# A change to a kernel

A Trainium2 kernel in raw Bass. Each change is traced through the code before it is run; then its result is given, and at the end why.

## The inputs

From the reference program:

~~~python
kernel_name = 'mk_dlrm_tower_d1_rec_r8_f4e223'
~~~

The reference program's inputs, by name, type and shape:

~~~text
r_dense_features: float32 [512, 128]
ids: int32 [512, 26]
tbl_0: float32 [1000, 128]
tbl_1: float32 [1250, 128]
tbl_2: float32 [1000, 128]
tbl_3: float32 [125000, 128]
tbl_4: float32 [1000, 128]
tbl_5: float32 [12500, 128]
tbl_6: float32 [1000, 128]
tbl_7: float32 [1000, 128]
tbl_8: float32 [1000, 128]
tbl_9: float32 [1000, 128]
tbl_10: float32 [1250, 128]
tbl_11: float32 [1000, 128]
tbl_12: float32 [1000, 128]
tbl_13: float32 [1250, 128]
tbl_14: float32 [1000, 128]
tbl_15: float32 [12500, 128]
tbl_16: float32 [12500, 128]
tbl_17: float32 [1250, 128]
tbl_18: float32 [12500, 128]
tbl_19: float32 [1000, 128]
tbl_20: float32 [1250, 128]
tbl_21: float32 [1250, 128]
tbl_22: float32 [1250, 128]
tbl_23: float32 [1250, 128]
tbl_24: float32 [1000, 128]
tbl_25: float32 [12500, 128]
W_top1: float32 [607, 512]
b_top1: float32 [512]
W_top2: float32 [512, 256]
b_top2: float32 [256]
W_top3: float32 [256, 1]
~~~

## The kernel

This version passes the check below.

~~~python
from contextlib import ExitStack
import concourse.bass as bass
from concourse import mybir
F32 = mybir.dt.float32
F32R = mybir.dt.float32r
I16 = mybir.dt.int16
I32 = mybir.dt.int32
U32 = mybir.dt.uint32
ALU = mybir.AluOpType
ACT = mybir.ActivationFunctionType
P = 128
HOT = (0, 2, 4, 6, 7, 8, 9, 11, 12, 14, 19, 24)
FULL, SHORT = 104, 13
APART = 7
def diagonal_at(row, chunk, n):
    if row < FULL:
        return APART * row + 1 + chunk
    i = row - FULL
    return (n + 1) * i + (APART, APART + SHORT * (n + 1), 2 * APART)[chunk]
def cold_fields(F):
    return [f for f in range(F) if f not in HOT]
def dlrm_tower(nc, ids, hot_ids, dense, hot_tables, tables, w1_in, w2_in, vec_in, scratch, out):
    B, F = ids.shape
    D = dense.shape[0]
    N = F + 1
    T = B // P
    COLD = cold_fields(F)
    S = len(HOT)
    C = -(-tables[HOT[0]].shape[0] // P)
    H1, H2 = w1_in.shape[2], w2_in.shape[2]
    O1, O2 = H1 // P, H2 // P
    Q = 4
    G = P // Q
    NQ = N * Q
    R = FULL + SHORT
    assert D == P and T == 4 and N == 27 and H1 == B and O2 == 2
    assert S % 2 == 0 and all(-(-tables[f].shape[0] // P) == C for f in HOT)
    SPLITS = 4
    groups = [COLD[i:i + 4] for i in range(0, len(COLD), 4)]
    NG = len(groups)
    TABLES = 5
    RINGS = 3
    GANGS = 4
    SPAN = G // GANGS
    REPACKS = 4
    PAIRS = S // 2
    WHOLE = PAIRS - 2
    MIDDLE = B // 2
    halved = [(p, h) for h in (0, 1) for p in range(WHOLE, PAIRS)]
    picks = [(2 * p + i, c, None) for p in range(WHOLE) for c in range(C) for i in (0, 1)]
    picks += [(2 * p + i, c, h) for p, h in halved for c in range(C) for i in (0, 1)]
    used_at = {u: n + 1 for n, u in enumerate(picks)}
    in_rounds = [(2 * p, None) for p in range(WHOLE)] + [(2 * p, h) for p, h in halved]
    made = [(s, c, h) for s, h in in_rounds for c in range(C - (1 if s else 2))]
    made_at = {u: n + 1 for n, u in enumerate(made)}
    by_act = [(s, c, h) for s, h in in_rounds for c in range(C - (1 if s else 2), C)]
    act_at = {u: n + 1 for n, u in enumerate(by_act)}
    kept = [(s, None) for s in range(2 * WHOLE)] + [(2 * p + i, h) for p, h in halved for i in (0, 1)]
    kept_at = {u: n + 1 for n, u in enumerate(kept)}
    BEHIND = {(1, 3): 0, (1, 7): 1, (2, 7): 2, (3, 3): 3, (3, 7): 4, (4, 3): 5, (4, 7): 6, (5, 7): 7}
    EARLY = len(BEHIND)
    assert list(BEHIND.values()) == list(range(EARLY)) and EARLY == 2 * NG and PAIRS == 6 and S % SPLITS == 0
    PARTS = [4, 4] + [2] * (S - 2)
    lows = [(s, i) for i in range(4) for s in (0, 1)]
    lows += [(2 * p + s, i) for p in range(1, PAIRS) for i in range(2) for s in (0, 1)]
    low_at = {u: n + 1 for n, u in enumerate(lows)}
    LOW_BEHIND = {0: (0, 0, 2, 2, 3, 4, 5, 5)}
    LOW_BEHIND.update({p: (0, 1, 3, 4) for p in range(1, WHOLE - 1)})
    LOW_BEHIND.update({WHOLE - 1: (0, 1, 3, 4, 5, 6), WHOLE: (1, 2), WHOLE + 1: (2, 3, 4, 5)})
    LEAD = 4
    HALVES = 2
    IN_HALVES = 4
    highs = [(s, i) for p in range(IN_HALVES // 2) for i in range(HALVES) for s in (2 * p, 2 * p + 1)]
    highs += [(s, None) for s in range(IN_HALVES, S)]
    hi_at = {u: n + 1 for n, u in enumerate(highs)}
    WARM = 12
    IDS_FIRST = (2, 4, S)
    AHEAD = 3
    with ExitStack() as ctx:
        def sb(name, shape, dt):
            return ctx.enter_context(nc.sbuf_tensor(name, shape, dt))
        def ps(name, shape, dt):
            return ctx.enter_context(nc.psum_tensor(name, shape, dt))
        def sem(name):
            return ctx.enter_context(nc.semaphore(name))
        ids_i = sb("ids_i", [P, T, F], I32)
        ids_bc = sb("ids_bc", [P, S, B], I16)
        ident = sb("ident", [P, P], F32)
        row_of = sb("row_of", [P, C], F32)
        row_of_i = sb("row_of_i", [P, C], I32)
        dense_t = sb("dense_t", [P, B], F32)
        rows = sb("rows", [P, RINGS, len(COLD), D], F32)
        table = sb("table", [P, TABLES, C, D], F32)
        table_hi = sb("table_hi", [P, SPLITS, C, D], F32R)
        table_lo = sb("table_lo", [P, SPLITS, C, D], F32R)
        one_hot = sb("one_hot", [P, C, 2, B], F32R)
        vecs_t = sb("vecs_t", [P, T, G, N, Q], F32)
        gram_s = sb("gram_s", [P, 2, N, G], F32)
        pairs = sb("pairs", [R, 2, Q, 3 * G], F32)
        w1 = sb("w1", [P, 5, H1], F32)
        w2 = sb("w2", [P, O1, H2], F32)
        vec = sb("vec", [P, O1 + 2 * O2], F32)
        h1 = sb("h1", [P, 2, O1, P], F32)
        square = h1[:].rearrange("p t o b -> p t (o b)")
        h2 = sb("h2", [P, 2, O2, P], F32)
        y = sb("y", [1, P, T], F32)
        first_ids = ids_bc[0:2, 0, :]
        first_ids_f = one_hot[0:2, C - 1, 0, :]
        chosen = one_hot[0:2, C - 1, 1, 0:2 * P].rearrange("k (s p) -> k s p", s=2)
        turned = [ps(f"turned{i}", [P, 4, P], F32) for i in range(2)]
        gram = [ps(f"gram{i}", [P, 4 * P], F32) for i in range(GANGS)]
        acc = [ps(f"acc{i}", [P, B], F32) for i in range(2)]
        ids_landed = sem("ids_landed")
        hot_ids_landed = [sem(f"hot_ids_landed{i}") for i in range(len(IDS_FIRST))]
        table_landed = [sem(f"table_landed{s}") for s in range(S)]
        half_landed = [sem(f"half_landed{s}") for s in range(2)]
        dense_landed = sem("dense_landed")
        w1_landed = sem("w1_landed")
        rest_landed = sem("rest_landed")
        group_landed = [[sem(f"group_landed{t}_{j}") for j in range(NG)] for t in range(T)]
        ident_zero = sem("ident_zero")
        chosen_ready = sem("chosen_ready")
        first_ids_ready = sem("first_ids_ready")
        ids_spread = sem("ids_spread")
        ids_kept_act = sem("ids_kept_act")
        ids_kept_dve = sem("ids_kept_dve")
        ident_ready = sem("ident_ready")
        iota_ready = sem("iota_ready")
        rows_ready = sem("rows_ready")
        tried = sem("tried")
        hi_ready = sem("hi_ready")
        lo_ready = sem("lo_ready")
        hot_dve = sem("hot_dve")
        hot_square = sem("hot_square")
        hot_act = sem("hot_act")
        hot_used = sem("hot_used")
        hot_kept = sem("hot_kept")
        dense_kept = sem("dense_kept")
        group_turned = sem("group_turned")
        group_kept_act = sem("group_kept_act")
        group_kept_dve = sem("group_kept_dve")
        gram_ready = sem("gram_ready")
        moved_act = sem("moved_act")
        moved_dve = sem("moved_dve")
        written = [sem(f"written{t}") for t in range(T)]
        repacked = [sem(f"repacked{t}") for t in range(T)]
        w1_ready = sem("w1_ready")
        acc_ready = sem("acc_ready")
        acc_kept = sem("acc_kept")
        out_written = sem("out_written")
        def one(t):
            return [("one", t, o) for o in range(O1)]
        def rest(t):
            return [("two", t, 0), ("two", t, 1), ("three", t, 0)]
        work = []
        for k in range(0, 2 * GANGS, 2):
            work += [("pick", k // GANGS, 2 * (k % GANGS) + n) for n in range(4)]
            work += [("gram", k // GANGS, k % GANGS), ("gram", k // GANGS, k % GANGS + 1)]
        work += [("turn", 2, 0), ("turn", 2, 1), ("one", 0, 0), ("turn", 2, 2), ("one", 0, 1), ("turn", 2, 3), ("one", 0, 2)]
        work += [("gram", 2, 0), ("one", 0, 3), ("gram", 2, 1), ("two", 0, 0), ("gram", 2, 2), ("two", 0, 1), ("gram", 2, 3)]
        work += [("turn", 3, 0), ("three", 0, 0)] + one(1)
        work += [("turn", 3, 1), ("two", 1, 0), ("turn", 3, 2), ("two", 1, 1), ("turn", 3, 3), ("three", 1, 0)]
        work += [("gram", 3, 0), ("gram", 3, 1), ("one", 2, 0), ("gram", 3, 2), ("gram", 3, 3)] + one(2)[1:]
        work += [("dense", T - 1, o) for o in range(O1)] + rest(2)[:2] + one(3)[:1] + rest(2)[2:] + one(3)[1:] + rest(3)
        layers = [u for u in work if u[0] in ("one", "two", "three")]
        acc_number = {u: n for n, u in enumerate(layers)}
        in_turn = [u for u in layers if u[:2] != ("one", T - 1)]
        follows = {u: in_turn[n - 2] for n, u in enumerate(in_turn) if n >= 2}
        def layer_bank(kind, t, o):
            if (kind, t) == ("one", T - 1):
                return turned[o][:].rearrange("d k b -> d (k b)")[:, 0:P] if o < 2 else gram[o - 2][:, 0:P]
            return acc[in_turn.index((kind, t, o)) % 2][:, 0:P]
        def hot_bank(s, h):
            bank = turned[s % 2][:].rearrange("d k b -> d (k b)") if s // 2 % 2 == 0 else acc[s % 2][:]
            return bank if h is None else bank[:, 0:MIDDLE]
        def hot_columns(s, h):
            return slice(0, B) if h is None else slice(MIDDLE * (s // 2 % 2), MIDDLE * (s // 2 % 2) + MIDDLE)
        def hot_samples(h):
            return slice(0, B) if h is None else slice(MIDDLE * h, MIDDLE * (h + 1))
        def two_of_hots(s, c, h):
            return one_hot[:, c, :, hot_columns(s, h)]
        def one_of_hots(s, c, h):
            return one_hot[:, c, s % 2, hot_columns(s, h)]
        def place_before(s, h):
            if h is None:
                return (s - 2, None)
            return (s - 2 if s // 2 == WHOLE else s - 4, None) if h == 0 else (s, 0)
        def slots(t, first, count):
            return vecs_t[:, t, :, first:first + count, :].rearrange("d g n s -> d n g s")
        def group_bank(t, j):
            n = group_number(t, j)
            return gram[n % 4][:].rearrange("p (k b) -> p k b", k=4) if n < EARLY else turned[n % 2][:]
        def group_number(t, j):
            return NG * t + j
        def gram_bank(g):
            return gram[g % GANGS][:, 0:SPAN * N].rearrange("p (i m) -> p m i", m=N)
        def gram_place(g):
            t, k = divmod(g, GANGS)
            return gram_s[:, t % 2, :, SPAN * k:SPAN * k + SPAN]
        def load_hot_ids(queue, i):
            a, b = (0, *IDS_FIRST)[i:i + 2]
            src = hot_ids[a:b, :].rearrange("(o s) b -> o s b", o=1).to_broadcast([P, b - a, B])
            queue.dma_start(ids_bc[:, a:b, :], src).then_inc(hot_ids_landed[i], 16)
        def write(queue, t, samples):
            queue.wait_ge(moved_act, GANGS // 2 * (t + 1))
            queue.wait_ge(moved_dve, GANGS // 2 * (t + 1))
            for s in samples:
                queue.dma_start(scratch[t, s], gram_s[G * s:G * s + G, t % 2, :, :].rearrange("p m g -> p (m g)")
                                ).then_inc(written[t], 16)
        def every(t, apart, first, count, units):
            flat = scratch[t].rearrange("s n x -> s (n x)")[:, first * G:(first + apart * count) * G]
            return flat.rearrange("s (n x) -> n s x", n=count)[:, :, 0:units * G]
        def repack(queue, t, parts):
            queue.wait_ge(written[t], 16 * Q)
            if t >= 2:
                queue.wait_ge(acc_ready, acc_number["one", t - 2, O1 - 1] + 1)
            for part in parts:
                if part == 0:
                    to = pairs[0:FULL, t % 2, :, :]
                    src = every(t, APART, 1, FULL, 3)
                else:
                    c = part - 1
                    to = pairs[FULL:R, t % 2, :, c * G:c * G + G]
                    src = every(t, N + 1, diagonal_at(FULL, c, N), SHORT, 1)
                queue.dma_start(to, src).then_inc(repacked[t], 16)
        block = ctx.enter_context(nc.Block())
        @block.sync
        def _(sp):
            def load_table(s):
                if s >= TABLES:
                    sp.wait_ge(lo_ready, low_at[s - TABLES, PARTS[s - TABLES] - 1])
                sp.dma_start(table[:, s % TABLES, :, :],
                             hot_tables[:, s * C:(s + 1) * C, :]).then_inc(table_landed[s], 16)
            half = C // HALVES
            for s in (0, 1):
                sp.dma_start(table[:, s, 0:half, :], hot_tables[:, s * C:s * C + half, :]).then_inc(half_landed[s], 16)
            for s in (0, 1):
                sp.dma_start(table[:, s, half:C, :], hot_tables[:, s * C + half:s * C + C, :]).then_inc(table_landed[s], 16)
            for s in range(2, S):
                if s >= AHEAD:
                    sp.wait_ge(table_landed[s - AHEAD], 16)
                load_table(s)
                if s == 2:
                    load_hot_ids(sp, 1)
                if s == 3:
                    load_hot_ids(sp, 2)
                if s == 5:
                    sp.dma_start(dense_t[:], dense).then_inc(dense_landed, 16)
            sp.dma_start(w1[:], w1_in).then_inc(w1_landed, 16)
            sp.dma_start(w2[:], w2_in).then_inc(rest_landed, 16)
            sp.dma_start(vec[:], vec_in).then_inc(rest_landed, 16)
            for t in range(T):
                write(sp, t, (0, 1))
                repack(sp, t, (0, 1) if t == T - 1 else range(REPACKS))
            sp.wait_ge(acc_kept, len(layers))
            sp.dma_start(out.rearrange("(a b) o -> a (b o)", a=1),
                         y[:].rearrange("a p t -> a (p t)")).then_inc(out_written, 16)
            sp.wait_ge(out_written, 16)
        @block.gpsimd
        def _(pool):
            pool.memset(ident[:], 0.0).then_inc(ident_zero, 1)
            pool.iota(row_of_i[:], pattern=[[1, C]], base=0, channel_multiplier=C).then_inc(iota_ready, 1)
            pool.wait_ge(ident_zero, 1)
            pool.affine_select(out=ident[:], in_=ident[:], compare_op=ALU.not_equal, fill=1.0, base=0,
                               pattern=[[-1, P]], channel_multiplier=1).then_inc(ident_ready, 1)
            pool.wait_ge(ids_landed, 16)
            for t in range(T):
                for j, group in enumerate(groups):
                    if t >= RINGS:
                        pool.wait_ge(group_turned, group_number(t - RINGS, j) + 1)
                    for f in group:
                        pool.indirect_dma_start(
                            rows[:, t % RINGS, COLD.index(f), :], None, tables[f],
                            bass.IndirectOffsetOnAxis(ap=ids_i[:, t, f:f + 1].bitcast(U32), axis=0),
                        ).then_inc(group_landed[t][j], 16)
        @block.vector
        def _(dve):
            dve.wait_ge(iota_ready, 1)
            nc.vector.tensor_copy(row_of[:], row_of_i[:]).then_inc(rows_ready, 1)
            dve.wait_ge(rows_ready, 1)
            dve.wait_ge(ident_ready, 1)
            nc.vector.tensor_copy(chosen, ident[0:2, 0:2].rearrange("k (s o) -> k s o", o=1).to_broadcast([2, 2, P])
                                  ).then_inc(chosen_ready, 1)
            dve.wait_ge(hot_ids_landed[0], 16)
            nc.vector.tensor_copy(first_ids_f, first_ids).then_inc(first_ids_ready, 1)
            dve.wait_ge(ids_spread, 2)
            nc.vector.tensor_copy(ids_bc[:, 1, :], acc[1][:]).then_inc(ids_kept_dve, 1)
            def ids_there(s):
                if s == 0:
                    dve.wait_ge(ids_kept_act, 1)
                    dve.wait_ge(ids_kept_dve, 1)
                if s in IDS_FIRST:
                    dve.wait_ge(hot_ids_landed[(0, *IDS_FIRST).index(s)], 16)
            def one_hots_made(p, c, h):
                if p:
                    s, was = place_before(2 * p, h)
                    dve.wait_ge(hot_used, used_at[s + 1, c, was])
                nc.vector.tensor_scalar(two_of_hots(2 * p, c, h), ids_bc[:, 2 * p:2 * p + 2, hot_samples(h)], row_of[:, c:c + 1],
                                        None, ALU.is_equal).then_inc(hot_dve, 1)
            def low_part(s, i):
                if s < IN_HALVES:
                    dve.wait_ge(hi_ready, hi_at[s, i * HALVES // PARTS[s]])
                elif i == 0:
                    dve.wait_ge(hi_ready, hi_at[s, None])
                    if s >= SPLITS:
                        dve.wait_ge(hot_used, used_at[s - SPLITS, C - 1, None])
                cs = slice(i * C // PARTS[s], (i + 1) * C // PARTS[s])
                nc.vector.tensor_tensor(table_lo[:, s % SPLITS, cs, :], table[:, s % TABLES, cs, :],
                                        table_hi[:, s % SPLITS, cs, :], ALU.subtract).then_inc(lo_ready, 1)
            ahead = iter(lows)
            for p, h in [(p, None) for p in range(WHOLE)] + [(p, 0) for p in range(WHOLE, PAIRS)]:
                ids_there(2 * p)
                for c in range(C - 1):
                    if (2 * p, c, h) in made_at:
                        one_hots_made(p, c, h)
                    for _ in range(LOW_BEHIND[p].count(c)):
                        low_part(*next(ahead))
            def step_made(n):
                p, c = WHOLE + n // C, n % C
                if p < PAIRS and c < C - 1:
                    if n >= LEAD:
                        dve.wait_ge(hot_used, used_at[2 * (WHOLE + (n - LEAD) // C) + 1, (n - LEAD) % C, 1])
                    one_hots_made(p, c, 1)
            for n in range(LEAD):
                step_made(n)
            dve.wait_ge(w1_landed, 16)
            nc.vector.tensor_tensor(w1[:, 0, :], w1[:, 0, :], w1[:, 1, :], ALU.add).then_inc(w1_ready, 1)
            def layer_kept(kind, t, o):
                n = acc_number[kind, t, o]
                dve.wait_ge(acc_ready, n + 1)
                if n == 0:
                    dve.wait_ge(rest_landed, 32)
                if kind == "three":
                    last = nc.vector.tensor_copy(y[0:1, :, t].rearrange("a (g s) -> a s g", s=4),
                                                 layer_bank(kind, t, o)[0:1, :].rearrange("a (s g) -> a s g", s=4))
                else:
                    to, bias = (h1, o) if kind == "one" else (h2, O1 + o)
                    last = nc.vector.tensor_scalar(to[:, t % 2, o, :], layer_bank(kind, t, o), vec[:, bias:bias + 1], 0.0,
                                                   ALU.add, ALU.max)
                last.then_inc(acc_kept, 1)
            def group_kept(t, j):
                dve.wait_ge(group_turned, group_number(t, j) + 1)
                nc.vector.tensor_copy(slots(t, 1 + S + 4 * j, len(groups[j])),
                                      group_bank(t, j)[:, 0:len(groups[j]), :].rearrange("d n (g s) -> d n g s", s=Q)).then_inc(group_kept_dve, 1)
            def pairs_moved(t, k):
                g = GANGS * t + k
                dve.wait_ge(gram_ready, g + 1)
                if k == 1 and t >= 2:
                    dve.wait_ge(written[t - 2], 16 * Q)
                nc.vector.tensor_copy(gram_place(g), gram_bank(g)).then_inc(moved_dve, 1)
            for kind, t, i in work:
                if kind == "pick":
                    step_made(C * t + i + LEAD)
                elif kind == "turn":
                    group_kept(t, i)
                elif kind == "gram":
                    if i % 2:
                        pairs_moved(t, i)
                elif kind in ("one", "two", "three"):
                    layer_kept(kind, t, i)
        @block.scalar
        def _(act):
            act.dma_start(first_ids, hot_ids[0:2, :]).then_inc(hot_ids_landed[0], 16)
            act.dma_start(ids_i[:], ids.rearrange("(p t) f -> p t f", t=T)).then_inc(ids_landed, 16)
            act.wait_ge(ident_ready, 1)
            nc.scalar.activation(square[:, 0, 0:1], ident[:, 0:1], ACT.Square).then_inc(tried, 1)
            act.wait_ge(tried, 1)
            act.wait_ge(ids_spread, 1)
            nc.scalar.activation(ids_bc[:, 0, :], acc[0][:], ACT.Copy).then_inc(ids_kept_act, 1)
            def squared(s, h=None, c=C - 1):
                n = act_at[s, c, h]
                if n == 1:
                    act.wait_ge(rows_ready, 1)
                if n == 1:
                    act.wait_ge(ids_kept_act, 1)
                    act.wait_ge(ids_kept_dve, 1)
                if not h and s in IDS_FIRST:
                    act.wait_ge(hot_ids_landed[(0, *IDS_FIRST).index(s)], 16)
                if n > 1:
                    act.wait_ge(hot_act, n - 1)
                nc.scalar.activation(square[:, :, hot_columns(s, h)], ids_bc[:, s:s + 2, hot_samples(h)],
                                     ACT.Square, scale=-1.0, bias=row_of[:, c:c + 1]).then_inc(hot_square, 1)
            def hot_last(s, h=None, c=C - 1):
                act.wait_ge(hot_square, act_at[s, c, h])
                if s:
                    then, was = place_before(s, h)
                    act.wait_ge(hot_used, used_at[then + 1, c, was])
                nc.scalar.activation(two_of_hots(s, c, h), square[:, :, hot_columns(s, h)], ACT.Relu,
                                     scale=-1.0, bias=1.0).then_inc(hot_act, 1)
            def keep_hot(s, h=None):
                act.wait_ge(hot_used, used_at[s, C - 1, h])
                tiles = slice(0, T) if h is None else slice(T // 2 * h, T // 2 * (h + 1))
                nc.scalar.activation(vecs_t[:, tiles, :, 1 + s, :].rearrange("d t g s -> d (t g) s"),
                                     hot_bank(s, h).rearrange("d (x s) -> d x s", s=Q), ACT.Copy).then_inc(hot_kept, 1)
            def groups_kept(p):
                for at in BEHIND:
                    if at[0] == p:
                        group_kept(*divmod(BEHIND[at], NG))
            def group_kept(t, j):
                act.wait_ge(group_turned, group_number(t, j) + 1)
                nc.scalar.activation(slots(t, 1 + S + 4 * j, len(groups[j])),
                                     group_bank(t, j)[:, 0:len(groups[j]), :].rearrange("d n (g s) -> d n g s", s=Q), ACT.Copy).then_inc(group_kept_act, 1)
            def high_part(s):
                act.wait_ge(table_landed[s], 16)
                if s >= SPLITS:
                    act.wait_ge(hot_used, used_at[s - SPLITS, C - 1, None])
                nc.scalar.activation(table_hi[:, s % SPLITS, :, :], table[:, s % TABLES, :, :],
                                     ACT.Copy).then_inc(hi_ready, 1)
            half = C // HALVES
            for s in (0, 1):
                act.wait_ge(half_landed[s], 16)
                nc.scalar.activation(table_hi[:, s, 0:half, :], table[:, s, 0:half, :], ACT.Copy).then_inc(hi_ready, 1)
            for s in (0, 1):
                act.wait_ge(table_landed[s], 16)
                nc.scalar.activation(table_hi[:, s, half:C, :], table[:, s, half:C, :], ACT.Copy).then_inc(hi_ready, 1)
            squared(0, c=C - 2)
            hot_last(0, c=C - 2)
            squared(0)
            hot_last(0)
            for i in range(HALVES):
                for s in (2, 3):
                    act.wait_ge(table_landed[s], 16)
                    nc.scalar.activation(table_hi[:, s, i * half:(i + 1) * half, :], table[:, s, i * half:(i + 1) * half, :],
                                         ACT.Copy).then_inc(hi_ready, 1)
            squared(2)
            keep_hot(0)
            keep_hot(1)
            for p in range(1, WHOLE):
                high_part(2 * p + 2)
                if p > 1:
                    high_part(2 * p + 3)
                hot_last(2 * p)
                if p > 1:
                    keep_hot(2 * p - 2)
                    keep_hot(2 * p - 1)
                if p == 1:
                    high_part(5)
                    act.wait_ge(dense_landed, 16)
                    for t in range(T):
                        last = nc.scalar.activation(vecs_t[:, t, :, 0, :],
                                                    dense_t[:, t * P:t * P + P].rearrange("d (s g) -> d g s", s=Q), ACT.Copy)
                    last.then_inc(dense_kept, 1)
                squared(2 * p + 2, None if p + 1 < WHOLE else 0)
                groups_kept(p)
            hot_last(S - 4, 0)
            high_part(S - 2)
            high_part(S - 1)
            keep_hot(S - 6)
            keep_hot(S - 5)
            squared(S - 2, 0)
            groups_kept(PAIRS - 2)
            hot_last(S - 2, 0)
            keep_hot(S - 4, 0)
            keep_hot(S - 3, 0)
            squared(S - 4, 1)
            hot_last(S - 4, 1)
            squared(S - 2, 1)
            groups_kept(PAIRS - 1)
            keep_hot(S - 2, 0)
            keep_hot(S - 1, 0)
            hot_last(S - 2, 1)
            def pairs_moved(t, k):
                g = GANGS * t + k
                act.wait_ge(gram_ready, g + 1)
                if k == 0 and t >= 2:
                    act.wait_ge(written[t - 2], 16 * Q)
                nc.scalar.activation(gram_place(g), gram_bank(g), ACT.Copy).then_inc(moved_act, 1)
            for kind, t, i in work:
                if kind == "pick" and i == C - 1:
                    keep_hot(2 * (WHOLE + t), 1)
                    keep_hot(2 * (WHOLE + t) + 1, 1)
                if kind == "gram":
                    if i % 2 == 0:
                        pairs_moved(t, i)
                    if i == GANGS - 1:
                        write(act, t, (2, 3))
                        if t == T - 1:
                            repack(act, t, (2, 3))
        @block.tensor
        def _(pe):
            def turn(t, j):
                n = group_number(t, j)
                if 4 <= n < EARLY:
                    pe.wait_ge(group_kept_act, n - 3)
                if n >= EARLY:
                    if n < EARLY + 2:
                        pe.wait_ge(hot_kept, kept_at[S - 1, 1])
                    else:
                        pe.wait_ge(group_kept_dve, n - EARLY - 1)
                pe.wait_ge(group_landed[t][j], 16 * len(groups[j]))
                for i, f in enumerate(groups[j]):
                    last = nc.tensor.transpose(group_bank(t, j)[:, i, :], rows[:, t % RINGS, COLD.index(f), :], ident[:])
                last.then_inc(group_turned, 1)
            def hot(s, c, h):
                if c == 0 and s >= 4:
                    pe.wait_ge(hot_kept, kept_at[(s, 0) if h else (s - 4, None)])
                if s < IN_HALVES and c % (C // HALVES) == 0:
                    pe.wait_ge(hi_ready, hi_at[s, c * HALVES // C])
                elif c == 0 and not h and s >= IN_HALVES:
                    pe.wait_ge(hi_ready, hi_at[s, None])
                first = s // 2 * 2
                if (first, c, h) in act_at:
                    pe.wait_ge(hot_act, act_at[first, c, h])
                else:
                    pe.wait_ge(hot_dve, made_at[first, c, h])
                picked = one_of_hots(s, c, h)
                nc.tensor.matmul(hot_bank(s, h), table_hi[:, s % SPLITS, c, :], picked, start=(c == 0), stop=False)
                pe.wait_ge(lo_ready, low_at[s, c * PARTS[s] // C])
                nc.tensor.matmul(hot_bank(s, h), table_lo[:, s % SPLITS, c, :], picked,
                                 start=False, stop=(c == C - 1)).then_inc(hot_used, 1)
            def gram_products(t, k):
                g = GANGS * t + k
                if k == 0:
                    if t == 0:
                        pe.wait_ge(hot_kept, kept_at[S - 1, 0])
                        pe.wait_ge(dense_kept, 1)
                        pe.wait_ge(group_kept_act, EARLY)
                    if t >= 1:
                        pe.wait_ge(group_kept_dve, NG * (t + 1) - EARLY)
                if t:
                    pe.wait_ge(moved_dve if k % 2 else moved_act, GANGS // 2 * (t - 1) + k // 2 + 1)
                for i in range(SPAN):
                    for s in range(Q):
                        one = vecs_t[:, t, SPAN * k + i, :, s]
                        last = nc.tensor.matmul(gram[k][G * s:G * s + N, i * N:i * N + N], one, one,
                                                start=True, stop=True)
                last.then_inc(gram_ready, 1)
            def dense_part(t, o):
                if (t, o) == (0, 0):
                    pe.wait_ge(w1_ready, 1)
                if t == T - 1 and o >= 2:
                    pe.wait_ge(moved_dve if o % 2 else moved_act, GANGS // 2 * t + 1)
                nc.tensor.matmul(layer_bank("one", t, o), w1[:, 0, o * P:o * P + P], dense_t[:, t * P:t * P + P],
                                 start=True, stop=False)
            def layer(kind, t, o):
                oc = slice(o * P, o * P + P)
                bank = layer_bank(kind, t, o)
                if (kind, t, o) in in_turn[:2]:
                    pe.wait_ge(hot_kept, kept_at[S - 1, 1])
                if (kind, t, o) in follows:
                    pe.wait_ge(acc_kept, acc_number[follows[kind, t, o]] + 1)
                if kind == "one":
                    if t < T - 1:
                        dense_part(t, o)
                    if o == 0:
                        pe.wait_ge(repacked[t], 16 * REPACKS)
                    for c in range(3):
                        last = nc.tensor.matmul(bank, w1[0:R, 2 + c, oc],
                                                pairs[:, t % 2, :, c * G:c * G + G],
                                                start=False, stop=(c == 2))
                elif kind == "two":
                    if (t, o) == (0, 0):
                        pe.wait_ge(rest_landed, 32)
                    for c in range(O1):
                        if o == 0:
                            pe.wait_ge(acc_kept, acc_number["one", t, c] + 1)
                        last = nc.tensor.matmul(bank, w2[:, c, oc], h1[:, t % 2, c, :],
                                                start=(c == 0), stop=(c == O1 - 1))
                else:
                    for c in range(O2):
                        pe.wait_ge(acc_kept, acc_number["two", t, c] + 1)
                        last = nc.tensor.matmul(bank[0:1, :], vec[:, O1 + O2 + c:O1 + O2 + c + 1],
                                                h2[:, t % 2, c, :], start=(c == 0), stop=(c == O2 - 1))
                last.then_inc(acc_ready, 1)
            pe.wait_ge(ident_ready, 1)
            for _ in range(WARM // 3):
                nc.tensor.matmul(gram[0][:, 0:P], ident[:], ident[:], start=True, stop=True)
            pe.wait_ge(chosen_ready, 1)
            pe.wait_ge(first_ids_ready, 1)
            for s in (0, 1):
                nc.tensor.matmul(acc[s][:], chosen[:, s, :], first_ids_f, start=True, stop=True).then_inc(ids_spread, 1)
            for _ in range(WARM // 3):
                nc.tensor.matmul(gram[0][:, 0:P], ident[:], ident[:], start=True, stop=True)
            for s, c, h in picks:
                if h == 1:
                    break
                hot(s, c, h)
                if s % 2 and (s // 2, c) in BEHIND:
                    turn(*divmod(BEHIND[s // 2, c], NG))
            for kind, t, i in work:
                if kind == "pick":
                    hot(2 * (WHOLE + t), i, 1)
                    hot(2 * (WHOLE + t) + 1, i, 1)
                elif kind == "turn":
                    turn(t, i)
                elif kind == "gram":
                    gram_products(t, i)
                elif kind == "dense":
                    dense_part(t, i)
                elif kind in ("one", "two", "three"):
                    layer(kind, t, i)
def kernel(**inputs):
    import numpy as _np
    import concourse.bacc as _bacc
    from concourse import mybir as _mybir
    from concourse.bass_utils import run_bass_kernel_spmd as _run
    given = {name: _np.ascontiguousarray(value) for name, value in inputs.items()}
    ids = given["ids"]
    batch, fields = ids.shape
    n, tiles = fields + 1, batch // P
    dense = given["r_dense_features"]
    width = dense.shape[1]
    cold = cold_fields(fields)
    tables = [given[f"tbl_{f}"] for f in range(fields)]
    hot_ids = ids[:, list(HOT)].reshape(P, tiles, len(HOT)).transpose(2, 1, 0).reshape(len(HOT), batch)
    dense_t = dense.reshape(P // 4, 4, tiles, width).transpose(3, 2, 1, 0).reshape(width, batch)
    hot = []
    for f in HOT:
        rows, wide = tables[f].shape
        chunks = -(-rows // P)
        padded = _np.zeros((P * chunks, wide), tables[f].dtype)
        padded[:rows] = tables[f]
        hot.append(padded.reshape(P, chunks, wide))
    w_top1 = given["W_top1"]
    hidden = w_top1.shape[1]
    field_of = [0] + [f + 1 for f in HOT] + [f + 1 for f in cold]
    pair_at = {pair: i for i, pair in enumerate((i, j) for i in range(n) for j in range(i + 1, n))}
    w1 = _np.zeros((P, 5, hidden), w_top1.dtype)
    w1[:, 0] = w_top1[:width]
    w1[:, 1] = w_top1[-width:]
    for row in range(FULL + SHORT):
        for c in range(3):
            pair = tuple(sorted(field_of[i] for i in divmod(diagonal_at(row, c, n), n)))
            w1[row, 2 + c] = w_top1[width + pair_at[pair]]
    w2 = given["W_top2"].reshape(hidden // P, P, -1).transpose(1, 0, 2)
    vec = _np.concatenate([given[name].reshape(-1, P).T for name in ("b_top1", "b_top2", "W_top3")], axis=1)
    nc = _bacc.Bacc("TRN2", target_bir_lowering=False, num_devices=1)
    arrays, aps = {}, {}
    sent = {"ids": ids, "hot_ids": hot_ids.astype(_np.int16), "dense": dense_t, "hot": _np.concatenate(hot, axis=1),
            "W_top1": w1, "W_top2": w2, "vec": vec}
    sent.update({f"tbl_{f}": tables[f] for f in cold})
    for name, value in sent.items():
        a = _np.ascontiguousarray(value)
        arrays[f"in_{name}"] = a
        aps[name] = nc.dram_tensor(f"in_{name}", a.shape, _mybir.dt.from_np(a.dtype), kind="ExternalInput").ap()
    scratch = nc.dram_tensor("scratch", (tiles, 4, P // 4, n * P // 4), _mybir.dt.float32, kind="Internal").ap()
    out = nc.dram_tensor("out_y", (batch, 1), _mybir.dt.float32, kind="ExternalOutput").ap()
    dlrm_tower(nc, aps["ids"], aps["hot_ids"], aps["dense"], aps["hot"],
               [aps[f"tbl_{f}"] if f in cold else tables[f] for f in range(fields)],
               aps["W_top1"], aps["W_top2"], aps["vec"], scratch, out)
    r = _run(nc, [arrays], core_ids=[0])
    return r.results[0]["out_y"]
~~~

## The check

Each version is built for the chip and then run in the instruction-level simulator with its race detector on. The run must end, and the outputs must be finite and agree with the reference within bounds. A version can fail by a data race, a semaphore race, a deadlock, NaN or inf, wrong values, a read of memory that it has not written, or a refusal by the build. The simulator fills memory that was never written with NaN and refuses most reads of bytes that still belong to an earlier tile.

## Change 1, to the kernel above

~~~diff
--- before.py
+++ after.py
@@ -73,7 +73,7 @@
     highs = [(s, i) for p in range(IN_HALVES // 2) for i in range(HALVES) for s in (2 * p, 2 * p + 1)]
     highs += [(s, None) for s in range(IN_HALVES, S)]
     hi_at = {u: n + 1 for n, u in enumerate(highs)}
-    WARM = 12
+    WARM = (3, 4)
     IDS_FIRST = (2, 4, S)
     AHEAD = 3
     with ExitStack() as ctx:
@@ -103,10 +103,10 @@
         h1 = sb("h1", [P, 2, O1, P], F32)
         square = h1[:].rearrange("p t o b -> p t (o b)")
         h2 = sb("h2", [P, 2, O2, P], F32)
-        y = sb("y", [1, P, T], F32)
+        y = sb("y", [P, T], F32)
         first_ids = ids_bc[0:2, 0, :]
-        first_ids_f = one_hot[0:2, C - 1, 0, :]
-        chosen = one_hot[0:2, C - 1, 1, 0:2 * P].rearrange("k (s p) -> k s p", s=2)
+        first_ids_f = one_hot[:, C - 1, 0, :]
+        chosen = one_hot[:, C - 1, 1, 0:2 * P].rearrange("k (s p) -> k s p", s=2)
         turned = [ps(f"turned{i}", [P, 4, P], F32) for i in range(2)]
         gram = [ps(f"gram{i}", [P, 4 * P], F32) for i in range(GANGS)]
         acc = [ps(f"acc{i}", [P, B], F32) for i in range(2)]
@@ -120,6 +120,7 @@
         group_landed = [[sem(f"group_landed{t}_{j}") for j in range(NG)] for t in range(T)]
         ident_zero = sem("ident_zero")
         chosen_ready = sem("chosen_ready")
+        zeros_ready = sem("zeros_ready")
         first_ids_ready = sem("first_ids_ready")
         ids_spread = sem("ids_spread")
         ids_kept_act = sem("ids_kept_act")
@@ -159,8 +160,8 @@
         work += [("turn", 2, 0), ("turn", 2, 1), ("one", 0, 0), ("turn", 2, 2), ("one", 0, 1), ("turn", 2, 3), ("one", 0, 2)]
         work += [("gram", 2, 0), ("one", 0, 3), ("gram", 2, 1), ("two", 0, 0), ("gram", 2, 2), ("two", 0, 1), ("gram", 2, 3)]
         work += [("turn", 3, 0), ("three", 0, 0)] + one(1)
-        work += [("turn", 3, 1), ("two", 1, 0), ("turn", 3, 2), ("two", 1, 1), ("turn", 3, 3), ("three", 1, 0)]
-        work += [("gram", 3, 0), ("gram", 3, 1), ("one", 2, 0), ("gram", 3, 2), ("gram", 3, 3)] + one(2)[1:]
+        work += [("turn", 3, 1), ("two", 1, 0), ("turn", 3, 2), ("turn", 3, 3), ("two", 1, 1)]
+        work += [("gram", 3, 0), ("gram", 3, 1), ("three", 1, 0), ("gram", 3, 2), ("gram", 3, 3)] + one(2)
         work += [("dense", T - 1, o) for o in range(O1)] + rest(2)[:2] + one(3)[:1] + rest(2)[2:] + one(3)[1:] + rest(3)
         layers = [u for u in work if u[0] in ("one", "two", "three")]
         acc_number = {u: n for n, u in enumerate(layers)}
@@ -253,8 +254,7 @@
                 write(sp, t, (0, 1))
                 repack(sp, t, (0, 1) if t == T - 1 else range(REPACKS))
             sp.wait_ge(acc_kept, len(layers))
-            sp.dma_start(out.rearrange("(a b) o -> a (b o)", a=1),
-                         y[:].rearrange("a p t -> a (p t)")).then_inc(out_written, 16)
+            sp.dma_start(out, y[:]).then_inc(out_written, 16)
             sp.wait_ge(out_written, 16)
         @block.gpsimd
         def _(pool):
@@ -279,11 +279,13 @@
             nc.vector.tensor_copy(row_of[:], row_of_i[:]).then_inc(rows_ready, 1)
             dve.wait_ge(rows_ready, 1)
             dve.wait_ge(ident_ready, 1)
-            nc.vector.tensor_copy(chosen, ident[0:2, 0:2].rearrange("k (s o) -> k s o", o=1).to_broadcast([2, 2, P])
+            nc.vector.memset(first_ids_f.bitcast(F32), 0.0).then_inc(zeros_ready, 1)
+            nc.vector.tensor_copy(chosen, ident[:, 0:2].rearrange("k (s o) -> k s o", o=1).to_broadcast([P, 2, P])
                                   ).then_inc(chosen_ready, 1)
+            dve.wait_ge(zeros_ready, 1)
             dve.wait_ge(hot_ids_landed[0], 16)
-            nc.vector.tensor_copy(first_ids_f, first_ids).then_inc(first_ids_ready, 1)
-            dve.wait_ge(ids_spread, 2)
+            nc.vector.tensor_copy(first_ids_f[0:2, :], first_ids).then_inc(first_ids_ready, 1)
+            dve.wait_ge(ids_spread, 1)
             nc.vector.tensor_copy(ids_bc[:, 1, :], acc[1][:]).then_inc(ids_kept_dve, 1)
             def ids_there(s):
                 if s == 0:
@@ -331,8 +333,7 @@
                 if n == 0:
                     dve.wait_ge(rest_landed, 32)
                 if kind == "three":
-                    last = nc.vector.tensor_copy(y[0:1, :, t].rearrange("a (g s) -> a s g", s=4),
-                                                 layer_bank(kind, t, o)[0:1, :].rearrange("a (s g) -> a s g", s=4))
+                    last = nc.vector.tensor_copy(y[:, t:t + 1], layer_bank(kind, t, o)[:, 0:1])
                 else:
                     to, bias = (h1, o) if kind == "one" else (h2, O1 + o)
                     last = nc.vector.tensor_scalar(to[:, t % 2, o, :], layer_bank(kind, t, o), vec[:, bias:bias + 1], 0.0,
@@ -365,7 +366,7 @@
             act.wait_ge(ident_ready, 1)
             nc.scalar.activation(square[:, 0, 0:1], ident[:, 0:1], ACT.Square).then_inc(tried, 1)
             act.wait_ge(tried, 1)
-            act.wait_ge(ids_spread, 1)
+            act.wait_ge(ids_spread, 2)
             nc.scalar.activation(ids_bc[:, 0, :], acc[0][:], ACT.Copy).then_inc(ids_kept_act, 1)
             def squared(s, h=None, c=C - 1):
                 n = act_at[s, c, h]
@@ -559,17 +560,17 @@
                 else:
                     for c in range(O2):
                         pe.wait_ge(acc_kept, acc_number["two", t, c] + 1)
-                        last = nc.tensor.matmul(bank[0:1, :], vec[:, O1 + O2 + c:O1 + O2 + c + 1],
-                                                h2[:, t % 2, c, :], start=(c == 0), stop=(c == O2 - 1))
+                        last = nc.tensor.matmul(bank[:, 0:1], h2[:, t % 2, c, :], vec[:, O1 + O2 + c:O1 + O2 + c + 1],
+                                                start=(c == 0), stop=(c == O2 - 1))
                 last.then_inc(acc_ready, 1)
             pe.wait_ge(ident_ready, 1)
-            for _ in range(WARM // 3):
+            for _ in range(WARM[0]):
                 nc.tensor.matmul(gram[0][:, 0:P], ident[:], ident[:], start=True, stop=True)
             pe.wait_ge(chosen_ready, 1)
             pe.wait_ge(first_ids_ready, 1)
-            for s in (0, 1):
+            for s in (1, 0):
                 nc.tensor.matmul(acc[s][:], chosen[:, s, :], first_ids_f, start=True, stop=True).then_inc(ids_spread, 1)
-            for _ in range(WARM // 3):
+            for _ in range(WARM[1]):
                 nc.tensor.matmul(gram[0][:, 0:P], ident[:], ident[:], start=True, stop=True)
             for s, c, h in picks:
                 if h == 1:
@@ -634,9 +635,9 @@
         arrays[f"in_{name}"] = a
         aps[name] = nc.dram_tensor(f"in_{name}", a.shape, _mybir.dt.from_np(a.dtype), kind="ExternalInput").ap()
     scratch = nc.dram_tensor("scratch", (tiles, 4, P // 4, n * P // 4), _mybir.dt.float32, kind="Internal").ap()
-    out = nc.dram_tensor("out_y", (batch, 1), _mybir.dt.float32, kind="ExternalOutput").ap()
+    out = nc.dram_tensor("out_y", (P, tiles), _mybir.dt.float32, kind="ExternalOutput").ap()
     dlrm_tower(nc, aps["ids"], aps["hot_ids"], aps["dense"], aps["hot"],
                [aps[f"tbl_{f}"] if f in cold else tables[f] for f in range(fields)],
                aps["W_top1"], aps["W_top2"], aps["vec"], scratch, out)
     r = _run(nc, [arrays], core_ids=[0])
-    return r.results[0]["out_y"]
+    return _np.ascontiguousarray(r.results[0]["out_y"].reshape(4, P // 4, tiles).transpose(1, 0, 2)).reshape(batch, 1)
~~~

### Trace

1. Hunks in order.
   - `WARM` becomes `(3, 4)`.
   - `y` goes from `[1, P, T]` to `[P, T]`.
   - `first_ids_f` and `chosen` widen from partitions 0:2 to all 128 of `one_hot[:, C-1, ...]`.
   - New semaphore `zeros_ready`.
   - `work` reorders the items around `turn 3` and `gram 3`.
   - The output DMA becomes `sp.dma_start(out, y[:])`.
   - DVE gains a memset of `first_ids_f` and a wider `chosen` copy, and its `ids_spread` wait drops from 2 to 1.
   - The "three" evacuation copies `[P, 1]`.
   - ACT waits `ids_spread` 2 instead of 1.
   - The "three" matmul swaps its operands.
   - Warm loops run 3 and 4 times, and the spread matmuls run `(1, 0)`.
   - `out_y` becomes `(P, tiles)` with a host permutation.

2. Warm matmuls. Both loops write `gram[0][:, 0:P]` from `ident` after `ident_ready`. The next writer of that bank is `turn(0, 0)` on the same engine, with `gram[n % 4]`, n = 0. Nothing reads the warm results. No other use of `WARM` remains with the old integer form.

3. Values of the spread matmuls. The contraction is now K = 128. Is every row written? `chosen[k, s, p] = ident[k, s]` is copied on all 128 partitions from `ident[:, 0:2]`, covering columns 0:256 of slot 1, exactly the view. `first_ids_f` is memset over 512 columns on 128 partitions, then rows 0:2 receive the ids. So acc[s][m, b] is the sum over k of ident[k, s]·first_ids_f[k, b], which is row s of the ids. Rows 2 to 127 add 0·0, with no NaN.

4. Order of the new DVE writes. The memset and `first_ids_f[0:2, :]` overlap. `dve.wait_ge(zeros_ready, 1)` lies between them, and the memset is the sole incrementer. The `chosen` copy sits between them in slot 1, disjoint from slot 0, and reads `ident` after `ident_ready`. PE waits `chosen_ready` and `first_ids_ready`; the latter comes from a copy that itself waited for the memset, so the zeros are ordered before PE too.

5. Legality of the memset. `first_ids_f.bitcast(F32)` keeps 4-byte elements, and `.bitcast` is used on an AP already for `ids_i`. The zero bits are the same in both types. Whether the builder tests how float32r matmul operands were produced is not shown, and the Trainium skill does not say; no printed line refuses it.

6. Swapped spread order. PE issues s = 1, then s = 0, each with `then_inc(ids_spread, 1)`. The Trainium skill (TensorE: Matmul & The Clock Gate) states that matmuls complete in program order, so value 1 means acc[1] is ready and value 2 means acc[0] is also ready. DVE waits 1 and reads `acc[1]`; ACT waits 2 and reads `acc[0]`. While PE writes acc[0], DVE reads acc[1], which is a different bank.

7. Could a reader of the temporary operands be overtaken, now that DVE waits only for 1? DVE writes `ids_bc[:, 1, :]`, not `first_ids`, which is slot 0. Slot 0 is overwritten by ACT after both matmuls, hence after `first_ids_ready`. The chunk `one_hot[:, C-1]` is next written by ACT's `hot_last(0)`, on an ACT stream already past `ids_spread` 2. DVE one-hots use `for c in range(C - 1)` and never touch C-1; they also start behind `ids_kept_act`. acc[0] and acc[1] are next written by `hot(2, ...)` and `hot(3, ...)`, behind one-hots made after both kept semaphores. These are closed.

8. Layer order after the `work` edit. Before: two(1,0), two(1,1), three(1,0), one(2,0), one(2,1)... After: the same sequence. Hence `acc_number`, `in_turn`, `follows` and the bank parity do not move. In `in_turn`, two(1,0) is 11, two(1,1) 12, three(1,0) 13 in acc[1], and one(2,0) 14 in acc[0].

9. Turns back to back. turn(3,2) is n = 14 and waits `group_kept_dve` 5 (groups 8 to 12), freeing turned[0] from 12. turn(3,3) is n = 15 and waits 6 (8 to 13). DVE keeps group 13 before two(1,0), and PE issues both before this point. two(1,1) waits on one(1,3), index 10, already kept. No cycle.

10. gram(3,0) waits `group_kept_dve` 8. DVE keeps group 15 before two(1,1), needing only turn(3,3), which PE issued earlier. It also waits `moved_act` 5, the move of (2,0). gram(3,1) waits `moved_dve` 5, gram(3,2) `moved_act` 6, gram(3,3) `moved_dve` 6; all belong to t = 2.

11. three(1,0) between gram(3,1) and gram(3,2). PE waits for two(1,0) and two(1,1) to be kept, both ahead of gram(3,1) on DVE. DVE's `pairs_moved(3, 1)` waits `gram_ready` 14 and `written[1]` 64; the SP and ACT writes of t = 1 need nothing later. DVE then takes three(1,0), then the move of (3,3). gram(3,2) and gram(3,3) do not need three(1,0) kept.

12. one(2,0) now comes after gram(3,3). It waits `repacked[2]` 64, and SP's repack of t = 2 needs `written[2]` and one(0,3). SP's repack of t = 3 needs one(1,3), also earlier. gram 3 does not need one(2,*). The "dense" items still follow one(2): turned banks are free by step 10's wait of 8, while gram[0] and gram[1] are guarded by `moved_act` 7 and `moved_dve` 7. That closes the cycle question.

13. `h1` and `h2` reuse. DVE writes `h1[:, 0]` for one(2,0) after `acc_ready` 15, past two(0,*). For `h2`, two(3,*) writes slot 1 after its own `acc_ready`, past three(1,0), index 13.

14. New "three" matmul. The stationary operand is h2 `[128, 128]`, the moving operand vec `[128, 1]`, and the output `[128, 1]` fp32 in one bank. Value: out[b] = sum over k of h2[k, b]·vec[k], unchanged mathematically. Both operands are F32; `rest_landed` was awaited at two(0,0). c = 0 starts and c = 1 stops, with no other group open in that bank because of `follows`. DVE reads all 128 written partitions into `y[:, t:t + 1]`, in disjoint columns.

15. Output order. Formerly column b = 32s + g of tile t went to p = 4g + s, flat 4p + t. Now out[32s + g, t] is reshaped to (4, 32, 4), transposed to (g, s, t), giving flat 4(4g + s) + t. The two agree. The DMA has shape (128, 4) on both sides and follows `acc_kept` = `len(layers)`; all columns of `y` are then written.

16. Space and semaphores. `y` shrinks from 2048 bytes to 16 bytes per partition. The semaphore total is about 73 of 256 on the core, of which some are reserved.

17. Weighing. No ordering gap, cycle, unwritten byte or permutation error was found. The riskiest access is the 128-row read of `first_ids_f`, closed by `dve.wait_ge(zeros_ready, 1)` ahead of the copy that raises `first_ids_ready`. The remaining doubt is a builder rule on the F32 memset under a float32r operand. The version is forecast to pass.

Verdict before the run: it passes the check (chance of passing: 87 in 100).

### Result

The version passed the check.

## Why change 1 passed

A near version failed with a data race:

~~~text
PsumBankConflict: PSUM bank conflict (core 0): Activation READ(acc0) and the earlier DVE READ(acc0) both use PSUM bank 6, partitions 0-31, and nothing orders them: the earlier instruction is DVE instruction #5 and engine Activation is only synchronized with DVE instructions through #4.
[cut]
~~~

From that version to this one (the hunks that bear on the fault; 3 others are left out):

~~~diff
--- before.py
+++ after.py
@@ -285,11 +286,10 @@
             dve.wait_ge(hot_ids_landed[0], 16)
             nc.vector.tensor_copy(first_ids_f[0:2, :], first_ids).then_inc(first_ids_ready, 1)
-            for s in (0, 1):
-                dve.wait_ge(ids_spread, s + 1)
-                last = nc.vector.tensor_scalar(one_hot[:, 0, s, :], acc[s][:], row_of[:, 0:1], None, ALU.is_equal)
-            last.then_inc(hot_dve, 1)
+            dve.wait_ge(ids_spread, 1)
+            nc.vector.tensor_copy(ids_bc[:, 1, :], acc[1][:]).then_inc(ids_kept_dve, 1)
             def ids_there(s):
                 if s == 0:
-                    dve.wait_ge(ids_kept_act, 2)
+                    dve.wait_ge(ids_kept_act, 1)
+                    dve.wait_ge(ids_kept_dve, 1)
                 if s in IDS_FIRST:
                     dve.wait_ge(hot_ids_landed[(0, *IDS_FIRST).index(s)], 16)
@@ -367,7 +367,6 @@
             nc.scalar.activation(square[:, 0, 0:1], ident[:, 0:1], ACT.Square).then_inc(tried, 1)
             act.wait_ge(tried, 1)
-            for s in (0, 1):
-                act.wait_ge(ids_spread, s + 1)
-                nc.scalar.activation(ids_bc[:, s, :], acc[s][:], ACT.Copy).then_inc(ids_kept_act, 1)
+            act.wait_ge(ids_spread, 2)
+            nc.scalar.activation(ids_bc[:, 0, :], acc[0][:], ACT.Copy).then_inc(ids_kept_act, 1)
             def squared(s, h=None, c=C - 1):
                 n = act_at[s, c, h]
@@ -569,5 +569,5 @@
             pe.wait_ge(chosen_ready, 1)
             pe.wait_ge(first_ids_ready, 1)
-            for s in (0, 1):
+            for s in (1, 0):
                 nc.tensor.matmul(acc[s][:], chosen[:, s, :], first_ids_f, start=True, stop=True).then_inc(ids_spread, 1)
             for _ in range(WARM[1]):
~~~

The easiest place to break is the evacuation of the two spread banks. The rule, from the message and the PSUM page alike: two engines may not touch one bank and 32-partition quadrant unordered, reads against reads included.

Here each bank has one reader. DVE runs `nc.vector.tensor_copy(ids_bc[:, 1, :], acc[1][:])` and ACT runs `nc.scalar.activation(ids_bc[:, 0, :], acc[0][:], ACT.Copy)`. PE issues `for s in (1, 0)`, and matmuls complete in program order. So `dve.wait_ge(ids_spread, 1)` means acc[1] is written, and `act.wait_ge(ids_spread, 2)` means acc[0] is too.

In the near version both engines looped `for s in (0, 1)` over `acc[s]`, held back only by `ids_spread`. Counting its DVE compute instructions (row_of copy, memset, `chosen`, `first_ids_f` copy) makes the acc[0] `tensor_scalar` the fifth. That matches "DVE instruction #5", while ACT was ordered only through #4, likely the `first_ids_f` copy, reached via PE. Bank 6 fits too: two `turned` and four `gram` banks come before acc[0].

The kernel before the change also gave each bank one reader. Later PE writes to acc wait for one-hots made after `ids_kept_act` and `ids_kept_dve`.

On a chip. No chip run of this version is shown, and a pass in the simulator leaves that open.

The trace in hindsight. The forecast was right. Step 6 decided it: one reader per bank, with PE's order matching the two `ids_spread` values; step 7 closes the later overwrites. Step 17 names the 128-row `first_ids_f` read as the riskiest access, although the near version broke at acc[0], a place step 6 had closed. Step 16 miscounts: "about 73 of 256"; the `sem(...)` calls add up to 74, still below the limit. The other numbers recount correctly, among them waits 5, 6, 7 and 8, `gram_ready` 14, `acc_ready` 15 and flat index 4(4g + s) + t. Step 5 rested on unseen builder behaviour; the pass settles that this builder accepts the F32 memset under a float32r operand.

To carry over. When work on PSUM results is split between DVE and ACT, list every reader of each bank: two engines that wait only for the producing matmul are unordered with each other, and even two reads conflict. If the matmul order or a wait count changes, check that each semaphore value still names the bank being read.
